# A change to a kernel

A Trainium2 kernel in raw Bass. Each change is traced through the code before it is run; then its result is given, and at the end why.

## The inputs

From the reference program:

~~~python
kernel_name = 'mk_adj_preln_d4_adj_r2_9004e2'
~~~

The reference program's inputs, by name, type and shape:

~~~text
x: float32 [16, 512, 128]
adj: float32 [16, 512, 512]
L0_gnn_W: float32 [128, 128]
L0_gnn_bias: float32 [128]
L0_gnn_prelu_a: float32 []
L1_gnn_gamma: float32 [128]
L1_gnn_beta: float32 [128]
L1_gnn_W_self: float32 [128, 128]
L1_gnn_W_neigh: float32 [128, 128]
L2_gnn_Wq: float32 [128, 128]
L2_gnn_Wk: float32 [128, 128]
L2_gnn_Wv: float32 [128, 128]
L2_gnn_Wo: float32 [128, 128]
L2_gnn_bo: float32 [128]
L3_gnn_w_se: float32 [3, 128]
L3_gnn_b_se: float32 [3]
L3_gnn_conv1_w: float32 [128, 128, 1]
L3_gnn_bn1_g: float32 [128]
L3_gnn_bn1_b: float32 [128]
L3_gnn_bn1_m: float32 [128]
L3_gnn_bn1_v: float32 [128]
L3_gnn_conv2_w: float32 [128, 128, 17]
L3_gnn_bn2_g: float32 [128]
L3_gnn_bn2_b: float32 [128]
L3_gnn_bn2_m: float32 [128]
L3_gnn_bn2_v: float32 [128]
L3_gnn_w_msg: float32 [128, 128]
L3_gnn_b_msg: float32 [128]
L3_gnn_w_ih: float32 [384, 256]
L3_gnn_b_ih: float32 [384]
L3_gnn_w_hh: float32 [384, 128]
L3_gnn_b_hh: float32 [384]
~~~

## The kernel

This version passes the check below. Parts that the changes do not touch are left out, as marked.

~~~python
from contextlib import ExitStack
import concourse.bass as bass
from concourse import mybir
F32 = mybir.dt.float32
BF16 = mybir.dt.bfloat16
ALU = mybir.AluOpType
ACT = mybir.ActivationFunctionType
AX = mybir.AxisListType
P = 128
B, N, D = 16, 512, 128
NT = N // P
HEADS, HD = 8, 16
HW = 32
TAPS = 17
PAD = TAPS // 2
EPS = 1e-5
ADJ_EPS = 1e-6
Q_PARTS = [0, 0, 1, 0, 2, 1]
K_PARTS = [0, 1, 0, 2, 0, 1]
SPLITS = len(Q_PARTS)
SCORE_ROWS = SPLITS * HD
MAX_ROWS = 3
NSE = 3
DIST_SQ = SPLITS * NSE
(GAMMA, BETA, PRELU, BN1G, BN1B, BN1M, BN1V, BN2G, BN2B, BN2M, BN2V, BIH, BHH) = (
    0, 1, 2, 3, 4, 5, 6, 7, 8, 9, 10, 11, 14)
NPAR = 17
SLOTS = 50
MAXES = 16
EXPS = 16
PROBS_LAG, USE_LAG = 1, 2
SLOT = dict(
    max0=3, turnM0=15, splitM0=16, max1=18, turnM1=30, splitM1=31, exp0=24, exp1=36,
    stats0=0, shift0=2, relu0=3, turn0=5, hT0=6, seq=7, colsum=7, seqcopy=8, agg=9, gcn=13, x1=14, degrs=16,
    shift1=16, relu1=17, stats2=19, turn2=22, xnT=23, uv=24, uscale=25, vcopy=26, lap=27, softin=31, soft=32,
    x2=34, shift3=36, relu3=37, turn3=39, hT3=40, qk=41, qkcopy=42, v=42, vcopy3=43, split=43,
    outT=1, norm=2, turnY=3, yT=4, proj=5, x3=6, shift4=8, relu4=9, turn4=10, hT4=11, conv1=12, conv1relu=13,
    emb=13, conv2=14, turnE=15, copyE=16, dist=17, near=18, nmp=22, nmpT=24, xconv=31, gru=33, gates=34,
    hidden=37, nin=38, new=40, back=42, x4=43,
)
def unit(slot, first):
    n = slot - first
    k = (2 * n + 2) // 3
    return k if 0 <= k < 8 and 3 * k // 2 == n else None
class Graph:
    def __init__(self, c, turn=None):
        self.c, self.turn = c, turn
        self.par = c % 2
    def __add__(self, k):
        return Graph(self.c + k, self.turn)
    def __sub__(self, k):
        return Graph(self.c - k, self.turn)
    def index(self):
        return self.c if self.turn is None else self.turn * 2 + self.c
    def count(self, per, k=0):
        first = per * self.c + k
        if self.turn is None:
            return max(first, 0)
        assert first > 0
        return self.turn * (2 * per) + first
    def loads(self, k=1):
        half = self.c // 2 + k
        if self.turn is None:
            return max(16 * half, 0)
        assert half > 0
        return self.turn * 16 + 16 * half
def wait(eng, sem, value):
    if isinstance(value, int) and value <= 0:
        return
    eng.wait_ge(sem, value)
def wait_alone(eng, sem, value, passed):
    if isinstance(value, int) and value <= 0:
        return
    eng.wait_ge(sem, value)
    eng.sem_inc(passed, 1)
def pipeline(eng, iteration):
    iteration(Graph(0), None, None)
    iteration(Graph(1), Graph(0), None)
    iteration(Graph(2), Graph(1), Graph(0))
    with eng.Fori(0, (B - 4) // 2) as turn:
        iteration(Graph(3, turn), Graph(2, turn), Graph(1, turn))
        iteration(Graph(4, turn), Graph(3, turn), Graph(2, turn))
    iteration(Graph(B - 1), Graph(B - 2), Graph(B - 3))
    iteration(None, Graph(B - 1), Graph(B - 2))
    iteration(None, None, Graph(B - 1))
def build(nc, x, adj_t, weights, rows, params, conv2, out):
    ctx = ExitStack()
    with ctx:
        def sb(name, shape, dt=F32):
            return ctx.enter_context(nc.sbuf_tensor(name, shape, dt))
        def ps(name, shape):
            return ctx.enter_context(nc.psum_tensor(name, shape, F32))
        def sem(name):
            return ctx.enter_context(nc.semaphore(name))
        wt = sb("wt", [P, 6, D])
        w_lap = sb("w_lap", [P, 2, D])
        w_self = sb("w_self", [P, D])
        w_emb = sb("w_emb", [P, D + NSE])
        w_gru = sb("w_gru", [P, 3, 3 * D])
        w_conv2 = sb("w_conv2", [P, TAPS, D])
        row = sb("row", [P, 3 * D + NSE])
        par = sb("par", [P, NPAR])
        bn_scale = sb("bn_scale", [P, 2])
        bn_shift = sb("bn_shift", [P, 2])
# ... lines 105 to 110 left out
        x_in = sb("x_in", [P, 2, NT, D])
        adj_T = sb("adj_T", [P, 2, NT, N])
        f_stat = sb("f_stat", [P, NT, 6])
        f_mom = sb("f_mom", [P, NT, 2])
        f_var = sb("f_var", [P, NT])
        f_rstd = sb("f_rstd", [P, NT])
        f_shift = sb("f_shift", [P, NT])
        f_h = sb("f_h", [P, NT, D])
        f_z = sb("f_z", [P, NT, D])
        f_hT = sb("f_hT", [P, N])
        seq = sb("seq", [P, NT, D + 1])
        gcn_pre = sb("gcn_pre", [P, NT, D])
        x1 = sb("x1", [P, NT, D])
# ... lines 124 to 129 left out
        v_lap = sb("v_lap", [P, NT, D])
        pre = sb("pre", [P, NT, D])
        soft = sb("soft", [P, NT, D])
        junk = sb("junk", [P, NT, N], BF16)
        x2 = sb("x2", [P, NT, D])
        x2b = sb("x2b", [P, 2, NT, D])
        qf = sb("qf", [P, N])
        kf = sb("kf", [P, N])
        q_part = sb("q_part", [P, 3, N], BF16)
        k_part = sb("k_part", [P, 3, N], BF16)
# ... lines 140 to 145 left out
        ex = sb("ex", [P, 3, 2, N])
        pr = sb("pr", [P, 3, 2, N])
        o_T = sb("o_T", [P, 2, N])
        r_sum = sb("r_sum", [P, 2, NT, 4])
        y = sb("y", [P, NT, D])
        y_T = sb("y_T", [P, N])
        x3 = sb("x3", [P, NT, D])
        t_stat = sb("t_stat", [P, NT, 6])
        t_mom = sb("t_mom", [P, NT, 2])
        t_var = sb("t_var", [P, NT])
        t_rstd = sb("t_rstd", [P, NT])
        t_shift = sb("t_shift", [P, NT])
        t_h = sb("t_h", [P, NT, D])
        t_hT = sb("t_hT", [P, N])
        conv_in = sb("conv_in", [P, N + 2 * PAD])
        emb = sb("emb", [P, NT, D + NSE])
        msg = sb("msg", [P, NT, D])
        s_rest = sb("s_rest", [P, 2, NT, NSE])
# ... lines 164 to 171 left out
        mask_T = sb("mask_T", [P, NT, N])
        near = sb("near", [P, NT, N])
        nmp_T = sb("nmp_T", [P, N])
        xconv_T = sb("xconv_T", [P, N])
        t_r = sb("t_r", [P, N])
        t_z = sb("t_z", [P, N])
        h_n = sb("h_n", [P, N])
        n_T = sb("n_T", [P, N])
        new_T = sb("new_T", [P, N])
        x4 = sb("x4", [P, NT, D])
        q_dram = nc.dram_tensor("q_dram", [2, 3, P, N], BF16).ap()
        k_dram = nc.dram_tensor("k_dram", [2, 3, P, N], BF16).ap()
        p_max = ps("p_max", [P, 2, N])
        p_exp = ps("p_exp", [P, 2, N])
        p_out = ps("p_out", [P, N])
        p_conv = ps("p_conv", [P, N])
        p_f = ps("p_f", [P, 2, N])
# ... lines 189 to 191 left out
        s_const = sem("constants_ready")
        s_bn = sem("bn_folded")
        s_bnv = sem("bn_var")
        s_x = [sem("x_loaded0"), sem("x_loaded1")]
        s_adj = [sem("adj_loaded0"), sem("adj_loaded1")]
        s_mask = sem("mask_loaded")
        s_fstat = sem("f_stats")
        s_fmom = sem("f_moments")
        s_fvar = sem("f_var_eps")
        s_frstd = sem("f_rstd")
        s_fshift = sem("f_shift")
        s_fh = sem("f_relu_h")
        s_fz = sem("f_scaled_z")
        s_fturn = sem("f_turned")
# ... lines 206 to 212 left out
        s_x1 = sem("x1_ready")
# ... lines 214 to 236 left out
        s_qs = sem("q_split")
        s_ks = sem("k_split")
        s_qd = sem("q_written")
        s_kd = sem("k_written")
# ... lines 241 to 266 left out
        s_thT = sem("t_hT_ready")
        s_c1 = sem("conv1_product")
        s_cin = sem("conv2_in")
        s_c2 = sem("conv2_product")
        s_embp = sem("embedding_product")
        s_emb = sem("embedding_biased")
        s_msg = sem("messages_ready")
# ... lines 274 to 286 left out
        s_gn = sem("gate_n_product")
# ... lines 288 to 298 left out
        s_passed_sp = sem("sp_waits_passed")
        s_passed_pool = sem("pool_waits_passed")
        s_passed_dve = sem("dve_waits_passed")
        s_out = [sem("stored0"), sem("stored1")]
        W0, WQ, WK, WV, WO, WC1 = range(6)
        N_WEIGHTS = 6 + 3 + 2 + 3 + 1 + 2
        N_CONST = 13
        def head_rows(t, group):
            return [group * 4 + (t % 2) * 2 + b for b in range(2)]
        block = ctx.enter_context(nc.Block())
        @block.sync
        def _(sp):
            for n, k in enumerate((0, 3, 4, 5, 6, 7)):
                sp.dma_start(wt[:, n, :], weights[k]).then_inc(s_weights, 16)
            sp.dma_start(w_self[:, :], weights[1]).then_inc(s_weights, 16)
            sp.dma_start(w_lap[:, 0, :], weights[2]).then_inc(s_weights, 16)
            sp.dma_start(w_emb[:, 0:D], weights[8]).then_inc(s_weights, 16)
            sp.dma_start(w_emb[:, D:D + NSE], rows[:, 3 * D + NSE:3 * D + 2 * NSE]).then_inc(s_weights, 16)
            sp.dma_start(row[:, :], rows[:, 0:3 * D + NSE]).then_inc(s_weights, 16)
            for k in range(3):
                sp.dma_start(w_gru[:, k, :].rearrange("p (a n) -> p a n", a=3),
                             weights[9 + 3 * k:12 + 3 * k].rearrange("a p n -> p a n")).then_inc(s_weights, 16)
            sp.dma_start(par[:, :], params).then_inc(s_weights, 16)
            sp.dma_start(w_conv2[:, 0:9, :], conv2[0:9].rearrange("k p n -> p k n")).then_inc(s_weights, 16)
            sp.dma_start(w_conv2[:, 9:TAPS, :], conv2[9:TAPS].rearrange("k p n -> p k n")).then_inc(s_weights, 16)
            def iteration(front, att, tail):
                if front:
                    wait_alone(sp, s_x1, (front - 2).count(1, 1), s_passed_sp)
                    sp.dma_start(x_in[:, front.par, :, :],
                                 x[front.index()].rearrange("(t p) d -> p t d", p=P)).then_inc(s_x[front.par], 16)
                    wait_alone(sp, s_pr, (front - 2).count(EXPS, EXPS), s_passed_sp)
                    sp.dma_start(adj_T[:, front.par, :, :],
                                 adj_t[front.index()].rearrange("(t p) n -> p t n", p=P)).then_inc(s_adj[front.par], 16)
                if tail:
                    wait_alone(sp, s_nm, tail.count(NT), s_passed_sp)
                    sp.dma_start(mask_T[:, :, :],
                                 adj_t[tail.index()].rearrange("(t p) n -> p t n", p=P)).then_inc(s_mask, 16)
                for group in range(2):
                    if att:
                        wait_alone(sp, s_mpart, att.count(10, 5 * (group + 1)), s_passed_sp)
                        for j in range(MAX_ROWS):
                            sp.dma_start(q_st[SCORE_ROWS + j:SCORE_ROWS + j + 1, att.par, 4 * group:4 * group + 4, :],
                                         max_part[:, group, j, :]).then_inc(s_mrow[group], 16)
                if front:
                    wait_alone(sp, s_qs, front.count(4, 4), s_passed_sp)
                    sp.dma_start(q_dram[front.par].rearrange("a p n -> p a n"), q_part[:, :, :]).then_inc(s_qd, 16)
                    wait_alone(sp, s_ks, front.count(4, 4), s_passed_sp)
                    sp.dma_start(k_dram[front.par].rearrange("a p n -> p a n"), k_part[:, :, :]).then_inc(s_kd, 16)
                    wait_alone(sp, s_ep, (front - 2).count(EXPS, EXPS), s_passed_sp)
                    wait_alone(sp, s_qd, front.count(16, 16), s_passed_sp)
                    for s, part in enumerate(Q_PARTS):
                        sp.dma_start(q_st[HD * s:HD * s + HD, front.par, :, :],
                                     q_dram[front.par, part].rearrange("(h d) n -> d h n", d=HD)
                                     ).then_inc(s_qst[front.par], 16)
                    wait_alone(sp, s_kd, front.count(16, 16), s_passed_sp)
                    for s, part in enumerate(K_PARTS):
                        sp.dma_start(k_st[HD * s:HD * s + HD, front.par, :, :],
                                     k_dram[front.par, part].rearrange("(h d) n -> d h n", d=HD)
                                     ).then_inc(s_kst[front.par], 16)
                if tail:
                    wait_alone(sp, s_x4, tail.count(1, 1), s_passed_sp)
                    sp.dma_start(out[tail.index()].rearrange("(t p) d -> p t d", p=P),
                                 x4[:, :, :]).then_inc(s_out[tail.par], 16)
            pipeline(sp, iteration)
            for parity in range(2):
                sp.wait_ge(s_out[parity], 16 * (B // 2))
        @block.gpsimd
        def _(pool):
# ... lines 367 to 378 left out
            pool.wait_ge(s_const, 8)
            pool.memset(k_st[SCORE_ROWS:P, :, :, :], 1.0).then_inc(s_const, 1)
            pool.wait_ge(s_const, 9)
            pool.memset(conv_in[:, :], 0.0).then_inc(s_const, 1)
            pool.memset(dl[:, :, :], 0.0).then_inc(s_const, 1)
            pool.memset(dr[:, :, :], 0.0).then_inc(s_const, 1)
            pool.wait_ge(s_const, 12)
            pool.memset(dr[:, :, DIST_SQ:DIST_SQ + 3], 0.0).then_inc(s_const, 1)
            pool.wait_ge(s_weights, 16 * N_WEIGHTS)
            pool.tensor_tensor(w_lap[:, 1, :], w_self[:, :], w_lap[:, 0, :], ALU.add).then_inc(s_bn, 1)
# ... lines 389 to 391 left out
            def inverse_root(var, mom, out_, s_mom, s_var, s_rstd, value):
                wait_alone(pool, s_mom, value, s_passed_pool)
                pool.tensor_scalar(var[:, :], mom[:, :, 1], EPS, None, ALU.add).then_inc(s_var, 1)
                pool.wait_ge(s_var, value)
                pool.tensor_tensor(out_[:, :], var[:, :], half_pow[:, 0:NT], ALU.pow).then_inc(s_rstd, 1)
            def iteration(front, att, tail):
                for slot in range(SLOTS):
                    if front:
                        for k, step in enumerate(("stats0", "x1", "stats2", "x2")):
                            if slot == SLOT[step]:
                                inverse_root(f_var, f_mom, f_rstd, s_fmom, s_fvar, s_frstd, front.count(4, k + 1))
                        if slot == SLOT["gcn"]:
                            pool.wait_ge(s_dfl, front.count(1, 1))
                            pool.tensor_tensor(deg_pow[:, :], deg_floor[:, :], half_pow[:, :], ALU.pow
                                               ).then_inc(s_dpow, 1)
                        if slot == SLOT["stats2"]:
                            pool.wait_ge(s_frstd, front.count(4, 3))
                            wait_alone(pool, s_fturn, front.count(3), s_passed_pool)
                            for t in range(NT):
                                last = pool.tensor_scalar(f_z[:, t, :], f_h[:, t, :], f_mom[:, t, 0:1],
                                                          f_rstd[:, t:t + 1], ALU.subtract, ALU.mult)
                            last.then_inc(s_fz, 1)
                        if slot == SLOT["x2"]:
                            pool.wait_ge(s_x2, front.count(1, 1))
                            wait(pool, s_x3, (front - 2).count(1, 1))
                            pool.tensor_tensor(x2b[:, front.par, :, :], x2[:, :, :],
                                               row[:, D:2 * D].unsqueeze(1).to_broadcast([P, NT, D]), ALU.add
                                               ).then_inc(s_x2b, 1)
                        if slot == SLOT["split"]:
                            pool.wait_ge(s_kf, front.count(1, 1))
                            wait_alone(pool, s_kd, front.count(16), s_passed_pool)
                            pool.tensor_scalar(k_part[:, 0, :], kf[:, :], 1.0, None, ALU.mult).then_inc(s_ks, 1)
                            pool.wait_ge(s_ks, front.count(4, 1))
                            pool.tensor_tensor(kf[:, :], kf[:, :], k_part[:, 0, :], ALU.subtract).then_inc(s_ks, 1)
                            wait_alone(pool, s_ks, front.count(4, 2), s_passed_pool)
                            pool.tensor_scalar(k_part[:, 1, :], kf[:, :], 1.0, None, ALU.mult).then_inc(s_ks, 1)
                            pool.wait_ge(s_ks, front.count(4, 3))
                            pool.tensor_tensor(k_part[:, 2, :], kf[:, :], k_part[:, 1, :], ALU.subtract
                                               ).then_inc(s_ks, 1)
                    if tail:
                        if slot == SLOT["x3"]:
                            inverse_root(t_var, t_mom, t_rstd, s_tmom, s_tvar, s_trstd, tail.count(1, 1))
                        if slot in (SLOT["near"], SLOT["near"] + 2):
                            pool.wait_ge(s_mask, tail.count(16, 16))
                            for t in range(slot - SLOT["near"], slot - SLOT["near"] + 2):
                                pool.wait_ge(s_near, tail.count(NT, t + 1))
                                pool.tensor_tensor(near[:, t, :], near[:, t, :], mask_T[:, t, :], ALU.mult
                                                   ).then_inc(s_nm, 1)
            pipeline(pool, iteration)
        @block.vector
        def _(dve):
# ... lines 443 to 449 left out
            dve.tensor_copy(gate_bias[:, 2:3], par[:, BHH + 2:BHH + 3]).then_inc(s_bnv, 1)
            dve.wait_ge(s_bnv, 6)
            dve.tensor_scalar(gate_bias[:, :], gate_bias[:, :], 0.5, None, ALU.mult).then_inc(s_bn, 1)
            dve.wait_ge(s_const, N_CONST)
            def norm_stats(src, stat, mom, s_stat, s_mom, value):
                for t in range(NT):
                    last = dve.bn_stats(stat[:, t, :], src[:, t, :])
                last.then_inc(s_stat, 1)
                wait_alone(dve, s_stat, value, s_passed_dve)
                for t in range(NT):
                    last = dve.bn_aggr(mom[:, t, :], stat[:, t, :])
                last.then_inc(s_mom, 1)
            def norm_shift(mom, rstd, shift, s_rstd, s_shift, value):
                dve.wait_ge(s_rstd, value)
                dve.scalar_tensor_tensor(out=shift[:, :], in0=mom[:, :, 0], scalar=-1.0, in1=rstd[:, :],
                                         op0=ALU.mult, op1=ALU.mult).then_inc(s_shift, 1)
            def take_max(att, k):
                h, half = k // 2, k % 2
                dve.wait_ge(s_mp, att.count(MAXES, k + 1))
                dve.tensor_reduce(maxes[:, h, 2 * half:2 * half + 2], p_max[:, :, :], AX.X, ALU.max).then_inc(s_mx, 1)
# ... lines 470 to 483 left out
            def probs(att, k):
                t = (k % 8) // 2
                dve.wait_ge(s_e, att.count(EXPS, k + 1))
                wait(dve, s_pv, att.count(EXPS, k + 1 - 3))
                r = k % 3
                dve.scalar_tensor_tensor(out=pr[:, r, :, :],
                                         in0=adj_T[:, att.par, t, :].unsqueeze(1).to_broadcast([P, 2, N]),
                                         scalar=ADJ_EPS, in1=ex[:, r, :, :], op0=ALU.add, op1=ALU.mult
                                         ).then_inc(s_pr, 1)
            def per_node(col):
                return col.unsqueeze(2).to_broadcast([P, NT, D])
            def iteration(front, att, tail):
                for slot in range(SLOTS):
                    if att:
                        for group in range(2):
# ... lines 499 to 503 left out
                            k = unit(slot - PROBS_LAG, SLOT[f"exp{group}"])
                            if k is not None:
                                probs(att, k + group * EXPS // 2)
                    if front:
                        if slot == SLOT["stats0"]:
                            dve.wait_ge(s_x[front.par], front.loads())
                            norm_stats(x_in[:, front.par], f_stat, f_mom, s_fstat, s_fmom, front.count(4, 1))
                        if slot == SLOT["shift0"]:
                            norm_shift(f_mom, f_rstd, f_shift, s_frstd, s_fshift, front.count(4, 1))
                        if slot == SLOT["seqcopy"]:
                            dve.wait_ge(s_seqp, front.count(1, 1))
                            dve.tensor_copy(seq[:, :, 0:D], p_f[:, 1, :].rearrange("p (t d) -> p t d", t=NT)
# ... lines 516 to 571 left out
                            norm_shift(f_mom, f_rstd, f_shift, s_frstd, s_fshift, front.count(4, 4))
                        if slot == SLOT["split"]:
                            dve.wait_ge(s_qf, front.count(1, 1))
                            wait(dve, s_qd, front.count(16))
                            dve.tensor_copy(q_part[:, 0, :], qf[:, :]).then_inc(s_qs, 1)
                            dve.wait_ge(s_qs, front.count(4, 1))
                            dve.tensor_tensor(qf[:, :], qf[:, :], q_part[:, 0, :], ALU.subtract).then_inc(s_qs, 1)
                            dve.wait_ge(s_qs, front.count(4, 2))
                            dve.tensor_copy(q_part[:, 1, :], qf[:, :]).then_inc(s_qs, 1)
                            dve.wait_ge(s_qs, front.count(4, 3))
                            dve.tensor_tensor(q_part[:, 2, :], qf[:, :], q_part[:, 1, :], ALU.subtract
                                              ).then_inc(s_qs, 1)
                    if tail:
# ... lines 585 to 597 left out
                        if slot == SLOT["x3"]:
                            dve.wait_ge(s_pj, tail.count(1, 1))
                            dve.wait_ge(s_x2b, tail.count(1, 1))
                            dve.tensor_tensor(x3[:, :, :], p_exp[:, 1, :].rearrange("p (t d) -> p t d", t=NT),
                                              x2b[:, tail.par, :, :], ALU.add).then_inc(s_x3, 1)
                            dve.wait_ge(s_x3, tail.count(1, 1))
                            norm_stats(x3, t_stat, t_mom, s_tstat, s_tmom, tail.count(1, 1))
                        if slot == SLOT["shift4"]:
                            norm_shift(t_mom, t_rstd, t_shift, s_trstd, s_tshift, tail.count(1, 1))
                        if slot == SLOT["emb"]:
                            dve.wait_ge(s_embp, tail.count(1, 1))
                            dve.tensor_tensor(emb[:, :, :], p_e4[:, :, 0:D + NSE],
                                              row[:, 2 * D:3 * D + NSE].unsqueeze(1).to_broadcast([P, NT, D + NSE]),
# ... lines 611 to 614 left out
                            def place(tile, parts, part, src, scale):
                                for n, q in enumerate(parts):
                                    if q == part:
                                        last = dve.tensor_scalar(tile[:, :, NSE * n:NSE * n + NSE], src, scale, None, ALU.mult)
                                return last
# ... lines 620 to 672 left out
                                                     op0=ALU.mult, op1=ALU.add).then_inc(s_new, 1)
                        if slot == SLOT["x4"]:
                            dve.wait_ge(s_nb, tail.count(1, 1))
                            wait(dve, s_out[(tail - 1).par], (tail - 1).loads())
                            dve.tensor_tensor(x4[:, :, :], p_conv[:, :].rearrange("p (t d) -> p t d", t=NT),
                                              x3[:, :, :], ALU.add).then_inc(s_x4, 1)
            pipeline(dve, iteration)
        @block.scalar
        def _(act):
            act.wait_ge(s_bn, 3)
            act.wait_ge(s_const, N_CONST)
            def relu_norm(dst, src, rstd, shift):
                for t in range(NT):
                    last = act.activation(dst[:, t, :], src[:, t, :], ACT.Relu, bias=shift[:, t:t + 1],
                                          scale=rstd[:, t:t + 1])
                return last
            def exps(att, k):
                act.wait_ge(s_ep, att.count(EXPS, k + 1))
                wait(act, s_pr, att.count(EXPS, k + 1 - 3))
                act.activation(ex[:, k % 3, :, :], p_exp[:, :, :], ACT.Exp).then_inc(s_e, 1)
            def iteration(front, att, tail):
                for slot in range(SLOTS):
                    if att:
                        for group in range(2):
# ... lines 697 to 700 left out
                                act.wait_ge(s_pv, att.count(EXPS, (group + 1) * EXPS // 2))
                                wait(act, s_on, att.count(1))
                                act.activation(o_T[:, group, :], p_out[:, :], ACT.Copy).then_inc(s_oT, 1)
                    if front:
                        if slot == SLOT["relu0"]:
                            act.wait_ge(s_fshift, front.count(3, 1))
                            relu_norm(f_h, x_in[:, front.par], f_rstd, f_shift).then_inc(s_fh, 1)
                        if slot == SLOT["hT0"]:
                            act.wait_ge(s_fturn, front.count(3, 1))
                            act.activation(f_hT[:, :], p_f[:, 0, :], ACT.Copy).then_inc(s_fhT, 1)
                        if slot == SLOT["colsum"]:
                            act.wait_ge(s_adj[front.par], front.loads())
                            for t in range(NT):
                                last = act.activation(junk[:, t, :], adj_T[:, front.par, t, :], ACT.Copy,
                                                      accum_out=deg[:, 0, t:t + 1])
                            last.then_inc(s_dout, 1)
                        if slot == SLOT["relu1"]:
# ... lines 718 to 738 left out
                            act.activation(f_hT[:, :], p_f[:, 0, :], ACT.Copy).then_inc(s_fhT, 1)
                        if slot == SLOT["qkcopy"]:
                            act.wait_ge(s_qp, front.count(1, 1))
                            wait(act, s_qs, front.count(4))
                            act.activation(qf[:, :], p_f[:, 1, :], ACT.Copy, scale=HD ** -0.5).then_inc(s_qf, 1)
                            act.wait_ge(s_kp, front.count(1, 1))
                            wait(act, s_ks, front.count(4))
                            act.activation(kf[:, :], p_f[:, 0, :], ACT.Copy).then_inc(s_kf, 1)
                        if slot == SLOT["vcopy3"]:
                            act.wait_ge(s_vp, front.count(1, 1))
# ... lines 749 to 752 left out
                    if tail:
# ... lines 754 to 761 left out
                            act.activation(t_hT[:, :], p_conv[:, :], ACT.Copy).then_inc(s_thT, 1)
                        if slot == SLOT["conv1relu"]:
                            act.wait_ge(s_c1, tail.count(1, 1))
                            act.activation(conv_in[:, PAD:PAD + N], p_conv[:, :], ACT.Relu, bias=bn_shift[:, 0:1],
                                           scale=bn_scale[:, 0:1]).then_inc(s_cin, 1)
                        for half in range(2):
                            if slot == SLOT["near"] + 2 * half:
# ... lines 769 to 791 left out
            pipeline(act, iteration)
        @block.tensor
        def _(pe):
            pe.wait_ge(s_bn, 3)
            pe.wait_ge(s_const, N_CONST)
            def turn(dst, src):
                for t in range(NT):
                    last = pe.transpose(dst[:, t * P:t * P + P], src(t), ident[:, :])
                return last
            def max_scores(att, k):
                h, half = k // 2, k % 2
                wait(pe, s_mx, att.count(MAXES, k))
                for b in range(2):
                    qb = 2 * half + b
                    last = pe.matmul(p_max[:, b, :], q_st[0:SCORE_ROWS, att.par, h, qb * P:qb * P + P],
                                     k_st[0:SCORE_ROWS, att.par, h, :], start=True, stop=True)
                last.then_inc(s_mp, 1)
# ... lines 809 to 824 left out
                    last = pe.matmul(p_out[HW * j:HW * j + HW, :], vals[:, att.par, t, h, :], pr[:, k % 3, b, :],
                                     start=(t == 0), stop=(t == NT - 1), skip_group_check=True)
                last.then_inc(s_pv, 1)
            def iteration(front, att, tail):
                for slot in range(SLOTS):
                    if att:
                        for group in range(2):
# ... lines 832 to 915 left out
                    if tail:
# ... lines 917 to 942 left out
                        k = slot - SLOT["conv2"]
                        if 0 <= k < TAPS:
                            if k == 0:
                                pe.wait_ge(s_cin, tail.count(1, 1))
                            mm = pe.matmul(p_conv[:, :], w_conv2[:, k, :], conv_in[:, k:k + N],
                                           start=(k == 0), stop=(k == TAPS - 1))
                            if k == TAPS - 1:
                                mm.then_inc(s_c2, 1)
                        if slot == SLOT["turnE"]:
# ... lines 952 to 974 left out
                        def gate(dst, cols, parts):
                            for n, (k, rhs) in enumerate(parts):
                                last = pe.matmul(dst, w_gru[:, k, cols * D:cols * D + D], rhs[:, :], start=(n == 0),
                                                 stop=(n == len(parts) - 1))
                            return last
# ... lines 980 to 997 left out
def kernel(**inputs):
# ... lines 999 to 1025 left out
    args = [nc.dram_tensor(k, v.shape, mybir.dt.from_np(v.dtype), kind="ExternalInput").ap()
            for k, v in arrays.items()]
    out = nc.dram_tensor("out", (B, N, D), F32, kind="ExternalOutput").ap()
# ... lines 1029 to 1032 left out
~~~

## The check

Each version is built for the chip and then run in the instruction-level simulator with its race detector on. The run must end, and the outputs must be finite and agree with the reference within bounds. A version can fail by a data race, a semaphore race, a deadlock, NaN or inf, wrong values, a read of memory that it has not written, or a refusal by the build. The simulator fills memory that was never written with NaN and refuses most reads of bytes that still belong to an earlier tile.

## Change 1, to the kernel above

~~~diff
--- before.py
+++ after.py
@@ -3,6 +3,7 @@
 from concourse import mybir
 F32 = mybir.dt.float32
 BF16 = mybir.dt.bfloat16
+F32R = mybir.dt.float32r
 ALU = mybir.AluOpType
 ACT = mybir.ActivationFunctionType
 AX = mybir.AxisListType
@@ -30,12 +31,13 @@
 EXPS = 16
 PROBS_LAG, USE_LAG = 1, 2
 SLOT = dict(
-    max0=3, turnM0=15, splitM0=16, max1=18, turnM1=30, splitM1=31, exp0=24, exp1=36,
-    stats0=0, shift0=2, relu0=3, turn0=5, hT0=6, seq=7, colsum=7, seqcopy=8, agg=9, gcn=13, x1=14, degrs=16,
-    shift1=16, relu1=17, stats2=19, turn2=22, xnT=23, uv=24, uscale=25, vcopy=26, lap=27, softin=31, soft=32,
-    x2=34, shift3=36, relu3=37, turn3=39, hT3=40, qk=41, qkcopy=42, v=42, vcopy3=43, split=43,
+    max0=1, turnM0=14, splitM0=15, max1=17, turnM1=29, splitM1=30, exp0=24, exp1=36,
+    stats0=42, shift0=44, relu0=45,
+    turn0=0, hT0=1, seq=2, colsum=2, seqcopy=3, agg=4, gcn=8, x1=9, degrs=11,
+    shift1=11, relu1=12, stats2=14, turn2=17, xnT=18, uv=19, uscale=20, vcopy=21, lap=22, softin=26, soft=27,
+    x2=29, shift3=31, relu3=32, turn3=34, hT3=35, qk=36, qkcopy=37, v=38, vcopy3=39, split=38,
     outT=1, norm=2, turnY=3, yT=4, proj=5, x3=6, shift4=8, relu4=9, turn4=10, hT4=11, conv1=12, conv1relu=13,
-    emb=13, conv2=14, turnE=15, copyE=16, dist=17, near=18, nmp=22, nmpT=24, xconv=31, gru=33, gates=34,
+    convsplit=13, emb=14, conv2=15, turnE=16, copyE=17, dist=18, near=19, nmp=22, nmpT=24, xconv=32, gru=33, gates=34,
     hidden=37, nin=38, new=40, back=42, x4=43,
 )
 def unit(slot, first):
@@ -74,15 +76,17 @@
     eng.wait_ge(sem, value)
     eng.sem_inc(passed, 1)
 def pipeline(eng, iteration):
-    iteration(Graph(0), None, None)
-    iteration(Graph(1), Graph(0), None)
-    iteration(Graph(2), Graph(1), Graph(0))
-    with eng.Fori(0, (B - 4) // 2) as turn:
-        iteration(Graph(3, turn), Graph(2, turn), Graph(1, turn))
-        iteration(Graph(4, turn), Graph(3, turn), Graph(2, turn))
-    iteration(Graph(B - 1), Graph(B - 2), Graph(B - 3))
-    iteration(None, Graph(B - 1), Graph(B - 2))
-    iteration(None, None, Graph(B - 1))
+    iteration(Graph(0), None, None, None)
+    iteration(Graph(1), Graph(0), None, None)
+    iteration(Graph(2), Graph(1), Graph(0), None)
+    iteration(Graph(3), Graph(2), Graph(1), Graph(0))
+    with eng.Fori(0, (B - 4) // 2 - 1) as turn:
+        iteration(Graph(4, turn), Graph(3, turn), Graph(2, turn), Graph(1, turn))
+        iteration(Graph(5, turn), Graph(4, turn), Graph(3, turn), Graph(2, turn))
+    iteration(Graph(B - 1), Graph(B - 2), Graph(B - 3), Graph(B - 4))
+    iteration(None, Graph(B - 1), Graph(B - 2), Graph(B - 3))
+    iteration(None, None, Graph(B - 1), Graph(B - 2))
+    iteration(None, None, None, Graph(B - 1))
 def build(nc, x, adj_t, weights, rows, params, conv2, out):
     ctx = ExitStack()
     with ctx:
@@ -97,7 +101,8 @@
         w_self = sb("w_self", [P, D])
         w_emb = sb("w_emb", [P, D + NSE])
         w_gru = sb("w_gru", [P, 3, 3 * D])
-        w_conv2 = sb("w_conv2", [P, TAPS, D])
+        w_conv2h = sb("w_conv2h", [P, TAPS, D], F32R)
+        w_conv2l = sb("w_conv2l", [P, TAPS, D], F32R)
         row = sb("row", [P, 3 * D + NSE])
         par = sb("par", [P, NPAR])
         bn_scale = sb("bn_scale", [P, 2])
@@ -130,7 +135,8 @@
         v_lap = sb("v_lap", [P, NT, D])
         pre = sb("pre", [P, NT, D])
         soft = sb("soft", [P, NT, D])
-        junk = sb("junk", [P, NT, N], BF16)
+        junk = [tile[:, half:half + 2, :].rearrange("p t d -> p (t d)").bitcast(BF16)
+                for tile in (soft, pre) for half in (0, 2)]
         x2 = sb("x2", [P, NT, D])
         x2b = sb("x2b", [P, 2, NT, D])
         qf = sb("qf", [P, N])
@@ -148,16 +154,16 @@
         o_T = sb("o_T", [P, 2, N])
         r_sum = sb("r_sum", [P, 2, NT, 4])
         y = sb("y", [P, NT, D])
-        y_T = sb("y_T", [P, N])
         x3 = sb("x3", [P, NT, D])
         t_stat = sb("t_stat", [P, NT, 6])
         t_mom = sb("t_mom", [P, NT, 2])
         t_var = sb("t_var", [P, NT])
         t_rstd = sb("t_rstd", [P, NT])
         t_shift = sb("t_shift", [P, NT])
-        t_h = sb("t_h", [P, NT, D])
+        t_h = y
         t_hT = sb("t_hT", [P, N])
-        conv_in = sb("conv_in", [P, N + 2 * PAD])
+        conv_h = sb("conv_h", [P, N + 2 * PAD], F32R)
+        conv_l = sb("conv_l", [P, N + 2 * PAD], F32R)
         emb = sb("emb", [P, NT, D + NSE])
         msg = sb("msg", [P, NT, D])
         s_rest = sb("s_rest", [P, 2, NT, NSE])
@@ -172,13 +178,14 @@
         mask_T = sb("mask_T", [P, NT, N])
         near = sb("near", [P, NT, N])
         nmp_T = sb("nmp_T", [P, N])
+        y_T = nmp_T
         xconv_T = sb("xconv_T", [P, N])
         t_r = sb("t_r", [P, N])
         t_z = sb("t_z", [P, N])
         h_n = sb("h_n", [P, N])
         n_T = sb("n_T", [P, N])
         new_T = sb("new_T", [P, N])
-        x4 = sb("x4", [P, NT, D])
+        w_conv2 = ex[:, :, :, :].rearrange("p a b n -> p (a b n)")[:, 0:TAPS * D].rearrange("p (k n) -> p k n", n=D)
         q_dram = nc.dram_tensor("q_dram", [2, 3, P, N], BF16).ap()
         k_dram = nc.dram_tensor("k_dram", [2, 3, P, N], BF16).ap()
         p_max = ps("p_max", [P, 2, N])
@@ -267,6 +274,8 @@
         s_thT = sem("t_hT_ready")
         s_c1 = sem("conv1_product")
         s_cin = sem("conv2_in")
+        s_ch = sem("conv2_in_high")
+        s_cl = sem("conv2_in_low")
         s_c2 = sem("conv2_product")
         s_embp = sem("embedding_product")
         s_emb = sem("embedding_biased")
@@ -302,7 +311,7 @@
         s_out = [sem("stored0"), sem("stored1")]
         W0, WQ, WK, WV, WO, WC1 = range(6)
         N_WEIGHTS = 6 + 3 + 2 + 3 + 1 + 2
-        N_CONST = 13
+        N_CONST = 14
         def head_rows(t, group):
             return [group * 4 + (t % 2) * 2 + b for b in range(2)]
         block = ctx.enter_context(nc.Block())
@@ -321,11 +330,12 @@
             sp.dma_start(par[:, :], params).then_inc(s_weights, 16)
             sp.dma_start(w_conv2[:, 0:9, :], conv2[0:9].rearrange("k p n -> p k n")).then_inc(s_weights, 16)
             sp.dma_start(w_conv2[:, 9:TAPS, :], conv2[9:TAPS].rearrange("k p n -> p k n")).then_inc(s_weights, 16)
-            def iteration(front, att, tail):
+            def iteration(head, front, att, tail):
+                if head:
+                    wait_alone(sp, s_x1, (head - 2).count(1, 1), s_passed_sp)
+                    sp.dma_start(x_in[:, head.par, :, :],
+                                 x[head.index()].rearrange("(t p) d -> p t d", p=P)).then_inc(s_x[head.par], 16)
                 if front:
-                    wait_alone(sp, s_x1, (front - 2).count(1, 1), s_passed_sp)
-                    sp.dma_start(x_in[:, front.par, :, :],
-                                 x[front.index()].rearrange("(t p) d -> p t d", p=P)).then_inc(s_x[front.par], 16)
                     wait_alone(sp, s_pr, (front - 2).count(EXPS, EXPS), s_passed_sp)
                     sp.dma_start(adj_T[:, front.par, :, :],
                                  adj_t[front.index()].rearrange("(t p) n -> p t n", p=P)).then_inc(s_adj[front.par], 16)
@@ -340,9 +350,9 @@
                             sp.dma_start(q_st[SCORE_ROWS + j:SCORE_ROWS + j + 1, att.par, 4 * group:4 * group + 4, :],
                                          max_part[:, group, j, :]).then_inc(s_mrow[group], 16)
                 if front:
-                    wait_alone(sp, s_qs, front.count(4, 4), s_passed_sp)
+                    wait_alone(sp, s_qs, front.count(3, 3), s_passed_sp)
                     sp.dma_start(q_dram[front.par].rearrange("a p n -> p a n"), q_part[:, :, :]).then_inc(s_qd, 16)
-                    wait_alone(sp, s_ks, front.count(4, 4), s_passed_sp)
+                    wait_alone(sp, s_ks, front.count(3, 3), s_passed_sp)
                     sp.dma_start(k_dram[front.par].rearrange("a p n -> p a n"), k_part[:, :, :]).then_inc(s_kd, 16)
                     wait_alone(sp, s_ep, (front - 2).count(EXPS, EXPS), s_passed_sp)
                     wait_alone(sp, s_qd, front.count(16, 16), s_passed_sp)
@@ -358,7 +368,7 @@
                 if tail:
                     wait_alone(sp, s_x4, tail.count(1, 1), s_passed_sp)
                     sp.dma_start(out[tail.index()].rearrange("(t p) d -> p t d", p=P),
-                                 x4[:, :, :]).then_inc(s_out[tail.par], 16)
+                                 x3[:, :, :]).then_inc(s_out[tail.par], 16)
             pipeline(sp, iteration)
             for parity in range(2):
                 sp.wait_ge(s_out[parity], 16 * (B // 2))
@@ -379,10 +389,11 @@
             pool.wait_ge(s_const, 8)
             pool.memset(k_st[SCORE_ROWS:P, :, :, :], 1.0).then_inc(s_const, 1)
             pool.wait_ge(s_const, 9)
-            pool.memset(conv_in[:, :], 0.0).then_inc(s_const, 1)
+            pool.memset(conv_h[:, :].bitcast(F32), 0.0).then_inc(s_const, 1)
+            pool.memset(conv_l[:, :].bitcast(F32), 0.0).then_inc(s_const, 1)
             pool.memset(dl[:, :, :], 0.0).then_inc(s_const, 1)
             pool.memset(dr[:, :, :], 0.0).then_inc(s_const, 1)
-            pool.wait_ge(s_const, 12)
+            pool.wait_ge(s_const, 13)
             pool.memset(dr[:, :, DIST_SQ:DIST_SQ + 3], 0.0).then_inc(s_const, 1)
             pool.wait_ge(s_weights, 16 * N_WEIGHTS)
             pool.tensor_tensor(w_lap[:, 1, :], w_self[:, :], w_lap[:, 0, :], ALU.add).then_inc(s_bn, 1)
@@ -394,12 +405,14 @@
                 pool.tensor_scalar(var[:, :], mom[:, :, 1], EPS, None, ALU.add).then_inc(s_var, 1)
                 pool.wait_ge(s_var, value)
                 pool.tensor_tensor(out_[:, :], var[:, :], half_pow[:, 0:NT], ALU.pow).then_inc(s_rstd, 1)
-            def iteration(front, att, tail):
+            def iteration(head, front, att, tail):
                 for slot in range(SLOTS):
+                    if head and slot == SLOT["stats0"]:
+                        inverse_root(f_var, f_mom, f_rstd, s_fmom, s_fvar, s_frstd, head.count(4, 1))
                     if front:
-                        for k, step in enumerate(("stats0", "x1", "stats2", "x2")):
+                        for k, step in enumerate(("x1", "stats2", "x2")):
                             if slot == SLOT[step]:
-                                inverse_root(f_var, f_mom, f_rstd, s_fmom, s_fvar, s_frstd, front.count(4, k + 1))
+                                inverse_root(f_var, f_mom, f_rstd, s_fmom, s_fvar, s_frstd, front.count(4, k + 2))
                         if slot == SLOT["gcn"]:
                             pool.wait_ge(s_dfl, front.count(1, 1))
                             pool.tensor_tensor(deg_pow[:, :], deg_floor[:, :], half_pow[:, :], ALU.pow
@@ -419,13 +432,10 @@
                                                ).then_inc(s_x2b, 1)
                         if slot == SLOT["split"]:
                             pool.wait_ge(s_kf, front.count(1, 1))
-                            wait_alone(pool, s_kd, front.count(16), s_passed_pool)
-                            pool.tensor_scalar(k_part[:, 0, :], kf[:, :], 1.0, None, ALU.mult).then_inc(s_ks, 1)
-                            pool.wait_ge(s_ks, front.count(4, 1))
                             pool.tensor_tensor(kf[:, :], kf[:, :], k_part[:, 0, :], ALU.subtract).then_inc(s_ks, 1)
-                            wait_alone(pool, s_ks, front.count(4, 2), s_passed_pool)
+                            wait_alone(pool, s_ks, front.count(3, 1), s_passed_pool)
                             pool.tensor_scalar(k_part[:, 1, :], kf[:, :], 1.0, None, ALU.mult).then_inc(s_ks, 1)
-                            pool.wait_ge(s_ks, front.count(4, 3))
+                            pool.wait_ge(s_ks, front.count(3, 2))
                             pool.tensor_tensor(k_part[:, 2, :], kf[:, :], k_part[:, 1, :], ALU.subtract
                                                ).then_inc(s_ks, 1)
                     if tail:
@@ -450,6 +460,9 @@
             dve.tensor_copy(gate_bias[:, 2:3], par[:, BHH + 2:BHH + 3]).then_inc(s_bnv, 1)
             dve.wait_ge(s_bnv, 6)
             dve.tensor_scalar(gate_bias[:, :], gate_bias[:, :], 0.5, None, ALU.mult).then_inc(s_bn, 1)
+            dve.tensor_copy(w_conv2h[:, :, :], w_conv2).then_inc(s_bnv, 1)
+            dve.wait_ge(s_bnv, 7)
+            dve.tensor_tensor(w_conv2l[:, :, :], w_conv2, w_conv2h[:, :, :].bitcast(F32), ALU.subtract).then_inc(s_bn, 1)
             dve.wait_ge(s_const, N_CONST)
             def norm_stats(src, stat, mom, s_stat, s_mom, value):
                 for t in range(NT):
@@ -492,7 +505,7 @@
                                          ).then_inc(s_pr, 1)
             def per_node(col):
                 return col.unsqueeze(2).to_broadcast([P, NT, D])
-            def iteration(front, att, tail):
+            def iteration(head, front, att, tail):
                 for slot in range(SLOTS):
                     if att:
                         for group in range(2):
@@ -504,12 +517,13 @@
                             k = unit(slot - PROBS_LAG, SLOT[f"exp{group}"])
                             if k is not None:
                                 probs(att, k + group * EXPS // 2)
+                    if head:
+                        if slot == SLOT["stats0"]:
+                            dve.wait_ge(s_x[head.par], head.loads())
+                            norm_stats(x_in[:, head.par], f_stat, f_mom, s_fstat, s_fmom, head.count(4, 1))
+                        if slot == SLOT["shift0"]:
+                            norm_shift(f_mom, f_rstd, f_shift, s_frstd, s_fshift, head.count(4, 1))
                     if front:
-                        if slot == SLOT["stats0"]:
-                            dve.wait_ge(s_x[front.par], front.loads())
-                            norm_stats(x_in[:, front.par], f_stat, f_mom, s_fstat, s_fmom, front.count(4, 1))
-                        if slot == SLOT["shift0"]:
-                            norm_shift(f_mom, f_rstd, f_shift, s_frstd, s_fshift, front.count(4, 1))
                         if slot == SLOT["seqcopy"]:
                             dve.wait_ge(s_seqp, front.count(1, 1))
                             dve.tensor_copy(seq[:, :, 0:D], p_f[:, 1, :].rearrange("p (t d) -> p t d", t=NT)
@@ -572,13 +586,10 @@
                             norm_shift(f_mom, f_rstd, f_shift, s_frstd, s_fshift, front.count(4, 4))
                         if slot == SLOT["split"]:
                             dve.wait_ge(s_qf, front.count(1, 1))
-                            wait(dve, s_qd, front.count(16))
-                            dve.tensor_copy(q_part[:, 0, :], qf[:, :]).then_inc(s_qs, 1)
-                            dve.wait_ge(s_qs, front.count(4, 1))
                             dve.tensor_tensor(qf[:, :], qf[:, :], q_part[:, 0, :], ALU.subtract).then_inc(s_qs, 1)
-                            dve.wait_ge(s_qs, front.count(4, 2))
+                            dve.wait_ge(s_qs, front.count(3, 1))
                             dve.tensor_copy(q_part[:, 1, :], qf[:, :]).then_inc(s_qs, 1)
-                            dve.wait_ge(s_qs, front.count(4, 3))
+                            dve.wait_ge(s_qs, front.count(3, 2))
                             dve.tensor_tensor(q_part[:, 2, :], qf[:, :], q_part[:, 1, :], ALU.subtract
                                               ).then_inc(s_qs, 1)
                     if tail:
@@ -598,12 +609,19 @@
                         if slot == SLOT["x3"]:
                             dve.wait_ge(s_pj, tail.count(1, 1))
                             dve.wait_ge(s_x2b, tail.count(1, 1))
+                            wait(dve, s_out[(tail - 1).par], (tail - 1).loads())
                             dve.tensor_tensor(x3[:, :, :], p_exp[:, 1, :].rearrange("p (t d) -> p t d", t=NT),
                                               x2b[:, tail.par, :, :], ALU.add).then_inc(s_x3, 1)
                             dve.wait_ge(s_x3, tail.count(1, 1))
                             norm_stats(x3, t_stat, t_mom, s_tstat, s_tmom, tail.count(1, 1))
                         if slot == SLOT["shift4"]:
                             norm_shift(t_mom, t_rstd, t_shift, s_trstd, s_tshift, tail.count(1, 1))
+                        if slot == SLOT["convsplit"]:
+                            dve.wait_ge(s_cin, tail.count(1, 1))
+                            dve.tensor_copy(conv_h[:, PAD:PAD + N], xconv_T[:, :]).then_inc(s_ch, 1)
+                            dve.wait_ge(s_ch, tail.count(1, 1))
+                            dve.tensor_tensor(conv_l[:, PAD:PAD + N], xconv_T[:, :],
+                                              conv_h[:, PAD:PAD + N].bitcast(F32), ALU.subtract).then_inc(s_cl, 1)
                         if slot == SLOT["emb"]:
                             dve.wait_ge(s_embp, tail.count(1, 1))
                             dve.tensor_tensor(emb[:, :, :], p_e4[:, :, 0:D + NSE],
@@ -673,13 +691,12 @@
                                                      op0=ALU.mult, op1=ALU.add).then_inc(s_new, 1)
                         if slot == SLOT["x4"]:
                             dve.wait_ge(s_nb, tail.count(1, 1))
-                            wait(dve, s_out[(tail - 1).par], (tail - 1).loads())
-                            dve.tensor_tensor(x4[:, :, :], p_conv[:, :].rearrange("p (t d) -> p t d", t=NT),
+                            dve.tensor_tensor(x3[:, :, :], p_conv[:, :].rearrange("p (t d) -> p t d", t=NT),
                                               x3[:, :, :], ALU.add).then_inc(s_x4, 1)
             pipeline(dve, iteration)
         @block.scalar
         def _(act):
-            act.wait_ge(s_bn, 3)
+            act.wait_ge(s_bn, 4)
             act.wait_ge(s_const, N_CONST)
             def relu_norm(dst, src, rstd, shift):
                 for t in range(NT):
@@ -690,7 +707,7 @@
                 act.wait_ge(s_ep, att.count(EXPS, k + 1))
                 wait(act, s_pr, att.count(EXPS, k + 1 - 3))
                 act.activation(ex[:, k % 3, :, :], p_exp[:, :, :], ACT.Exp).then_inc(s_e, 1)
-            def iteration(front, att, tail):
+            def iteration(head, front, att, tail):
                 for slot in range(SLOTS):
                     if att:
                         for group in range(2):
@@ -701,17 +718,18 @@
                                 act.wait_ge(s_pv, att.count(EXPS, (group + 1) * EXPS // 2))
                                 wait(act, s_on, att.count(1))
                                 act.activation(o_T[:, group, :], p_out[:, :], ACT.Copy).then_inc(s_oT, 1)
+                    if head and slot == SLOT["relu0"]:
+                        act.wait_ge(s_fshift, head.count(3, 1))
+                        wait(act, s_fturn, head.count(3))
+                        relu_norm(f_h, x_in[:, head.par], f_rstd, f_shift).then_inc(s_fh, 1)
                     if front:
-                        if slot == SLOT["relu0"]:
-                            act.wait_ge(s_fshift, front.count(3, 1))
-                            relu_norm(f_h, x_in[:, front.par], f_rstd, f_shift).then_inc(s_fh, 1)
                         if slot == SLOT["hT0"]:
                             act.wait_ge(s_fturn, front.count(3, 1))
                             act.activation(f_hT[:, :], p_f[:, 0, :], ACT.Copy).then_inc(s_fhT, 1)
                         if slot == SLOT["colsum"]:
                             act.wait_ge(s_adj[front.par], front.loads())
                             for t in range(NT):
-                                last = act.activation(junk[:, t, :], adj_T[:, front.par, t, :], ACT.Copy,
+                                last = act.activation(junk[t], adj_T[:, front.par, t, :], ACT.Copy,
                                                       accum_out=deg[:, 0, t:t + 1])
                             last.then_inc(s_dout, 1)
                         if slot == SLOT["relu1"]:
@@ -739,10 +757,12 @@
                             act.activation(f_hT[:, :], p_f[:, 0, :], ACT.Copy).then_inc(s_fhT, 1)
                         if slot == SLOT["qkcopy"]:
                             act.wait_ge(s_qp, front.count(1, 1))
-                            wait(act, s_qs, front.count(4))
+                            wait(act, s_qd, front.count(16))
+                            act.activation(q_part[:, 0, :], p_f[:, 1, :], ACT.Copy, scale=HD ** -0.5)
                             act.activation(qf[:, :], p_f[:, 1, :], ACT.Copy, scale=HD ** -0.5).then_inc(s_qf, 1)
                             act.wait_ge(s_kp, front.count(1, 1))
-                            wait(act, s_ks, front.count(4))
+                            wait(act, s_kd, front.count(16))
+                            act.activation(k_part[:, 0, :], p_f[:, 0, :], ACT.Copy)
                             act.activation(kf[:, :], p_f[:, 0, :], ACT.Copy).then_inc(s_kf, 1)
                         if slot == SLOT["vcopy3"]:
                             act.wait_ge(s_vp, front.count(1, 1))
@@ -762,7 +782,8 @@
                             act.activation(t_hT[:, :], p_conv[:, :], ACT.Copy).then_inc(s_thT, 1)
                         if slot == SLOT["conv1relu"]:
                             act.wait_ge(s_c1, tail.count(1, 1))
-                            act.activation(conv_in[:, PAD:PAD + N], p_conv[:, :], ACT.Relu, bias=bn_shift[:, 0:1],
+                            wait(act, s_gn, tail.count(1))
+                            act.activation(xconv_T[:, :], p_conv[:, :], ACT.Relu, bias=bn_shift[:, 0:1],
                                            scale=bn_scale[:, 0:1]).then_inc(s_cin, 1)
                         for half in range(2):
                             if slot == SLOT["near"] + 2 * half:
@@ -792,7 +813,7 @@
             pipeline(act, iteration)
         @block.tensor
         def _(pe):
-            pe.wait_ge(s_bn, 3)
+            pe.wait_ge(s_bn, 4)
             pe.wait_ge(s_const, N_CONST)
             def turn(dst, src):
                 for t in range(NT):
@@ -825,7 +846,7 @@
                     last = pe.matmul(p_out[HW * j:HW * j + HW, :], vals[:, att.par, t, h, :], pr[:, k % 3, b, :],
                                      start=(t == 0), stop=(t == NT - 1), skip_group_check=True)
                 last.then_inc(s_pv, 1)
-            def iteration(front, att, tail):
+            def iteration(head, front, att, tail):
                 for slot in range(SLOTS):
                     if att:
                         for group in range(2):
@@ -943,9 +964,11 @@
                         k = slot - SLOT["conv2"]
                         if 0 <= k < TAPS:
                             if k == 0:
-                                pe.wait_ge(s_cin, tail.count(1, 1))
-                            mm = pe.matmul(p_conv[:, :], w_conv2[:, k, :], conv_in[:, k:k + N],
-                                           start=(k == 0), stop=(k == TAPS - 1))
+                                pe.wait_ge(s_cl, tail.count(1, 1))
+                            pe.matmul(p_conv[:, :], w_conv2h[:, k, :], conv_h[:, k:k + N], start=(k == 0), stop=False)
+                            pe.matmul(p_conv[:, :], w_conv2l[:, k, :], conv_h[:, k:k + N], start=False, stop=False)
+                            mm = pe.matmul(p_conv[:, :], w_conv2h[:, k, :], conv_l[:, k:k + N], start=False,
+                                           stop=(k == TAPS - 1))
                             if k == TAPS - 1:
                                 mm.then_inc(s_c2, 1)
                         if slot == SLOT["turnE"]:
~~~

### Trace

1. The hunks in order.
 - `F32R` is a new name. `SLOT` is renumbered: `stats0/shift0/relu0` go to 42/44/45, `convsplit=13` is new, and the front and conv2 steps move.
 - `pipeline` gains a fourth stage, `head`, with prologue 0..3, a `Fori` over `(B - 4) // 2 - 1`, and an epilogue.
 - `w_conv2h/w_conv2l` and `conv_h/conv_l` (F32R) replace `w_conv2` and `conv_in`. `w_conv2` becomes a view of `ex`, `junk` views of `soft` and `pre`, `t_h = y`, `y_T = nmp_T`, and `x4` becomes `x3`.
 - Semaphores `s_ch`, `s_cl` are added. `N_CONST` is 14; the Pool wait is 13.
 - SP loads `x_in` for `head`; `s_qs/s_ks` count 3 per graph; the store reads `x3`.
 - Pool: `inverse_root` stats0 runs for head; the split loses its first copy.
 - DVE: weight split, stats0/shift0 for head, shorter split, `s_out` wait moved to x3, new convsplit.
 - ACT: relu0 for head with an `s_fturn` wait, junk tiles, part 0 written at qkcopy, conv1relu into `xconv_T`.
 - PE: `s_bn` 4, three matmuls per tap.

2. Constants. `memset(conv_h)` and `memset(conv_l)` replace one memset, so 13 becomes 14 and the wait before the last `dr` memset becomes 13. DVE's added `.then_inc(s_bn, 1)` makes 3 into 4, and both ACT and PE wait for 4. The counts agree.

3. Does `w_conv2`, now lying in `ex`, get overwritten by `exps` before the split reads it? `TAPS * D` = 2176 floats, and `ex` holds 3·2·512 = 3072. ACT begins with `act.wait_ge(s_bn, 4)`, which includes the `w_conv2l` subtraction, so no `exps` precedes it. Whether DVE has waited for the weights stands partly in omitted lines, though it reads `par` there already, and the DMA sum must be waited for in full. The overwrite is excluded.

4. Space. Added: 8704 bytes per partition for the second conv2 weight and 2112 for the second input. Removed: junk 4096, y_T 2048, t_h 2048, x4 2048. Growth is 576 bytes, which is small; the total cannot be formed with lines left out.

5. Is `q_part[:, 0]` at qkcopy ordered? ACT waits `s_qd` at `front.count(16)`, meaning the previous graph's write-out is complete. SP issued that only after `s_qs` at 3 per graph, so the older reads of `qf` are finished too. DVE reads part 0 after `s_qf`, raised by the later ACT instruction; the Trainium skill states ScalarE's queue is strict FIFO. The k side is the same with `s_kd`, `s_ks`. The split's increments are now subtract, copy, subtract: 1, 2, 3, and the waits on 1 and 2 match.

6. Could head's stats0 overwrite what front still uses? At slot 42 Pool writes `f_rstd`, which ACT relu3 reads at slot 32. Pool has passed `s_kf` at slot 38, which descends from relu3 through turn3 and the qk products. DVE writes `f_shift` after passing `s_qf`, which descends the same way. `f_h` is guarded by `wait(act, s_fturn, head.count(3))`: three turns for every earlier graph. These hold for consecutive graphs.

7. Conv input: ACT writes `xconv_T` after `s_gn` of the previous tail, DVE splits it after `s_cin`, and PE waits `s_cl`. `conv_h` is rewritten only after the next `s_cin`, which follows on a conv1 product issued after the earlier conv2 on PE. The store now reads `x3`; the next write at x3 waits `s_out` of tail−1. Both close.

8. The pipeline, run by hand with B = 16. The old loop had `(16 - 4) // 2` = 6 turns, fronts 3+2·turn and 4+2·turn: 3..14, followed by 15. This fixes `Fori` as end-exclusive, with every graph visited. The new prologue gives heads 0, 1, 2, 3. The loop has 6 − 1 = 5 turns, heads 4+2·turn and 5+2·turn: turn 0 gives 4, 5; turn 2 gives 8, 9; turn 4 gives 12, 13. The line after it is `iteration(Graph(B - 1), Graph(B - 2), Graph(B - 3), Graph(B - 4))`, that is head 15, front 14, att 13, tail 12.

9. The last loop call had head 13, front 12, att 11, tail 10. Does anything run head 14, front 13, att 12, tail 11? The printed `pipeline` has no such call: heads 4..14 are eleven calls, and two-per-turn pairs give ten. Every engine shares `pipeline`, so every engine skips the same call.

10. What the skip does to counts. `Graph(15)` has no turn, so its waits are absolute. SP's first instruction in that call is `wait_alone(sp, s_x1, (head - 2).count(1, 1), ...)`: graph 13, value 14. Fronts 0..12 have produced 13 increments of `s_x1`, taking the one per graph that the waits require. The fourteenth can only come from front 14's x1.

11. Can front 14 get there without SP? Its `adj_T` load stands behind this wait in SP's stream. ACT's colsum waits `s_adj[front.par]` for `front.loads()` with c = 14: 16·8 = 128. Parity-0 loads made so far are fronts 0, 2, ..., 12, seven loads, 112. ACT stops at slot 2, or earlier at hT0, slot 1, which waits `s_fturn` at 14·3+1 = 43. Fronts 0..12 gave 39, so one more turn makes at most 40. DVE's seqcopy wants `s_seqp` at 15 and at most 14 can arrive. None of these values can be reached, so x1 is never made and SP never moves.

12. Does the last part of SP also fail? It needs both `s_out` at 128; the skipped tail 11 leaves parity 1 one store short. It is beyond the first stop anyway.

13. Weighing: the aliases and head moves traced above are ordered. The skipped pipeline call is certain on every schedule: after ten loop iterations the engines wait for counts that no remaining instruction can supply. The forecast is a hang, when the simulator reaches the first epilogue call.

Verdict before the run: it deadlocks (chance of passing: 3 in 100).

### Result

The version deadlocked.

~~~text
DeadlockException: Deadlock detected!
simulate(): machine quiescent with 26 timeline(s) still parked — deadlock:
  core 0 I-2232: parked on SemWait { wait: SyncWait { sync_type: semaphore, id: 156, ant_name: Some("max_scores"), wait_mode: sem_ge_imm, wait_value: Some(209), wait_reg: None }, receive_overhead_ns: 7 }
  core 0 I-350: parked on SemWait { wait: SyncWait { sync_type: semaphore, id: 124, ant_name: Some("x1_ready"), wait_mode: sem_ge_imm, wait_value: Some(14), wait_reg: None }, receive_overhead_ns: 0 }
  core 0 I-3681: parked on SemWait { wait: SyncWait { sync_type: semaphore, id: 116, ant_name: Some("f_turned"), wait_mode: sem_ge_imm, wait_value: Some(43), wait_reg: None }, receive_overhead_ns: 8 }
[cut]
~~~

## Trying a fix

Steps 9 to 11 found this: the pipeline never runs head 14. I-350, parked on x1_ready at 14, and f_turned at 43 are its counts; max_scores at 209 is 16·13 + 1, for attention graph 13. The rest is cut. A repair must supply the missing call.

~~~diff
--- before.py
+++ after.py
@@ -84,4 +84,5 @@
         iteration(Graph(4, turn), Graph(3, turn), Graph(2, turn), Graph(1, turn))
         iteration(Graph(5, turn), Graph(4, turn), Graph(3, turn), Graph(2, turn))
+    iteration(Graph(B - 2), Graph(B - 3), Graph(B - 4), Graph(B - 5))
     iteration(Graph(B - 1), Graph(B - 2), Graph(B - 3), Graph(B - 4))
     iteration(None, Graph(B - 1), Graph(B - 2), Graph(B - 3))
~~~

Heads become 0..3, ten in the loop, then 14 and 15; front, att and tail each also visit 0..15 once, so the absolute counts after the loop continue from the loop's. Parities alternate and both s_out sums reach 128. The call adds no tile or semaphore. The remaining risk is an order fault in the epilogue, or numerics of the split convolution, which the stopped run never compared; both look less likely than a pass. Chance of passing: 88 in 100.

The patched version passed the check.

The run confirms that the added call supplies the missing graphs: the epilogue ends and the outputs agree, though the patched version was not run on a chip. The patch cures the fault and gives up nothing of the change. In the first cause, `x1_ready` at 14 and `f_turned` at 43 read as "its counts"; both are waits of the call with head 15, the first for graph 13, the second for front 14.

## Why change 1 failed

The rule comes from the code: each call of `iteration` raises the semaphores of the stages it runs by one graph's share, and the absolute counts after the loop assume that every earlier graph ran. Before the change, six turns ended at front 14, next to the call for front 15. A chip would hang too (not run): the Trainium skill's page on hangs lists unsatisfiable semaphore waits as a cause.

The trace in hindsight. The forecast of a hang was right. Steps 8 and 9 decided it, and steps 10 and 11 recount the waits correctly. Step 5 leans on ScalarE's FIFO queue for a write that carries no semaphore; a strict FIFO queue orders the two ACT instructions. Steps 3, 6, 7 and parts of 11 rest on left-out lines (the weight wait, relu3, conv1, the producer of `s_seqp`). The patched version keeps that code and passes, which settles those doubts for the simulator only. Step 12's missing store for tail 11 is the same fault and is gone from the patched version.

To carry over. When a software pipeline gains a stage, list which graph each prologue, loop and epilogue call covers, first and last turn included, and check that the waits of the first call after the loop can be met by the calls that ran and by that call itself.
